# Axial row and column attention, then Gaussian-windowed row and column attention

A Trainium2 kernel in raw Bass, and a series of changes to it. Each change is traced through the code, then its result is given.

The kernel runs eight batches, each a 16 by 16 grid of 256-channel tokens, through a prologue, a `Fori` loop per engine and a tail. TensorE transposes the tokens, projects queries, keys and values and forms the products in eight PSUM banks. ScalarE and VectorE empty those banks, normalise, and split values into high and low `FP32R` parts. GpSimd does part of the SBUF elementwise work, and the sync and ScalarE queues issue the DMAs. The engines share no implicit order: counting semaphores, awaited in the loops at a value that grows with the batch index, order the handovers of banks and buffers.

## The inputs

The reference program's inputs, by name, type and shape:

~~~text
x: float32 [8, 16, 16, 256]
L0_conv_w_qkv0: float32 [256, 768]
L0_conv_w_out0: float32 [256, 256]
L0_conv_w_qkv1: float32 [256, 768]
L0_conv_w_out1: float32 [256, 256]
L1_conv_Wq: float32 [256, 256]
L1_conv_bq: float32 [256]
L1_conv_Wk: float32 [256, 256]
L1_conv_bk: float32 [256]
L1_conv_Wv: float32 [256, 256]
L1_conv_bv: float32 [256]
L1_conv_Wo: float32 [256, 256]
L1_conv_bo: float32 [256]
L1_conv_sigma: float32 [1]
~~~

## The kernel

This version passes the check below. Parts that the changes do not touch are left out, as marked.

~~~python
import concourse.bass as bass
from concourse import mybir
from contextlib import ExitStack
FP32 = mybir.dt.float32
FP32R = mybir.dt.float32r
INT32 = mybir.dt.int32
ALU = mybir.AluOpType
ACT = mybir.ActivationFunctionType
AX = mybir.AxisListType
BATCHES, SIDE, DIM = 8, 16, 256
TOKENS = SIDE * SIDE
P = 128
TT = TOKENS // P
CC = DIM // P
HEAD = 16
GROUP = 8
SQUARE = 32
GROUPS = SQUARE // GROUP
EPS = 1e-5
QUAD = 32
QUADS = P // QUAD
TILES = 2 * TT
PAIR = 32
PAIRS = P // PAIR
FOUR = 2 * PAIR
HALVES = P // FOUR
SEQS = P // SIDE
NEAR = SEQS // HALVES
FAR = 1.0e30
FEW = 2
STEPS = 8
WIDE = DIM + 2
BY_SYNC = SEQS - 2
def tile_of(n):
    return 1 - n // TT, n % TT
def build(nc, x, w_qkv0, w_out0, w_qkv1, w_out1, wq, bq, wk, bk, wv, bv, wo, bo, sigma, out):
    with ExitStack() as ctx:
        def sb(name, shape, dt=FP32):
            return ctx.enter_context(nc.sbuf_tensor(name, shape, dt))
        def sem(name):
            return ctx.enter_context(nc.semaphore(name))
# ... lines 42 to 91 left out
        coef = [sb(f"coef{k}", [P, 2, SQUARE]) for k in range(2)]
        rstd, nbias = [t[:, 0, :] for t in coef], [t[:, 1, :] for t in coef]
        xn = [sb(f"xn{k}", [P, CC, TOKENS]) for k in range(2)]
        xn_hi = [sb(f"xn_hi{k}", [P, CC, TOKENS], FP32R) for k in range(2)]
        xn_lo = [sb(f"xn_lo{k}", [P, CC, TOKENS], FP32R) for k in range(2)]
# ... lines 97 to 128 left out
        bank = [ctx.enter_context(nc.psum_tensor(f"bank{i}", [P, 512], FP32)) for i in range(8)]
# ... lines 130 to 141 left out
        proj_bank, q_bank = [bank[0], bank[2], bank[4], bank[5]], [bank[7], bank[0]]
        norm_bank = [bank[1], bank[6]]
        first_bank = [bank[0], bank[3]]
        fold_bank, values_fold_bank, first_q_bank = bank[7], bank[1], bank[7]
# ... lines 146 to 148 left out
        w_loaded = [sem(f"w_loaded{i}") for i in range(2)]
        qk_loaded, first_half_ready = sem("qk_loaded"), sem("first_half_ready")
        wout_loaded, l1_loaded, bias_loaded = sem("wout_loaded"), sem("l1_loaded"), sem("bias_loaded")
        iota_done, const_step, consts_ready = sem("iota_done"), sem("const_step"), sem("consts_ready")
        blank_ready = sem("blank_ready")
        head_ready = sem("head_ready")
        w_hi_done, w_split = sem("w_hi_done"), sem("w_split")
        fold_ready, fold_hi_done, fold_split = sem("fold_ready"), sem("fold_hi_done"), sem("fold_split")
        wot_ready, wot_done, bias_step = sem("wot_ready"), sem("wot_done"), sem("bias_step")
        r_split = sem("r_split")
        xt_ready = [sem(f"xt_ready{k}") for k in range(2)]
        norm_step = [sem(f"norm_step{k}") for k in range(2)]
        mv_cleared = sem("mv_cleared")
        var_ready = [sem(f"var_ready{k}") for k in range(2)]
        rstd_ready = [sem(f"rstd_ready{k}") for k in range(2)]
        coef_ready = [sem(f"coef_ready{k}") for k in range(2)]
        xn_ready = [sem(f"xn_ready{k}") for k in range(2)]
        xn_hi_done = [sem(f"xn_hi_done{k}") for k in range(2)]
        xn_split = [sem(f"xn_split{k}") for k in range(2)]
        res_loaded, turned = sem("res_loaded"), sem("turned")
        kv_proj, kv_taken = sem("kv_proj"), sem("kv_taken")
        v_cleared, v_placed = sem("v_cleared"), [sem(f"v_placed{axis}") for axis in range(2)]
        q_proj, q_taken = sem("q_proj"), sem("q_taken")
        pe_waited = sem("pe_waited")
        kv_ready, o_ready = sem("kv_ready"), sem("o_ready")
        kv_masked, kv_masked_act = sem("kv_masked"), sem("kv_masked_act")
        o_even_done, o_done, ot_ready = sem("o_even_done"), sem("o_done"), sem("ot_ready")
        o_hi_done, o_lo_done = sem("o_hi_done"), sem("o_lo_done")
        y_ready, x1_ready, x1b_ready = sem("y_ready"), sem("x1_ready"), sem("x1b_ready")
        t_ready, t_hi_done, t_lo_done = sem("t_ready"), sem("t_hi_done"), sem("t_lo_done")
        row_done = sem("row_done")
        vp_ready, vp_hi_done, vp_lo_done = sem("vp_ready"), sem("vp_hi_done"), sem("vp_lo_done")
        s_ready, logits_done, max_ready = sem("s_ready"), sem("logits_done"), sem("max_ready")
        exp_done, sums_inverted = sem("exp_done"), sem("sums_inverted")
        soft_step, attn_ready = sem("soft_step"), sem("attn_ready")
# ... lines 184 to 196 left out
        def by_axis(ap, axis):
            return ap.rearrange("p (h w) -> p w h", h=SIDE) if axis == 0 else ap.rearrange("p (h w) -> p h w", h=SIDE)
        LAST = BATCHES - 1
        block = ctx.enter_context(nc.Block())
        @block.sync
        def _(sp):
# ... lines 203 to 234 left out
            def batch(b, has_prev, next_batches):
                if next_batches >= 2:
                    next_x(b + 2)
                if next_batches >= 1:
                    place_v(b + 1, 1)
                    place_v(b + 1, 0, range(SEQS if next_batches >= 2 else BY_SYNC))
                    next_residual(b + 1)
                if has_prev:
# ... lines 243 to 257 left out
        def _(pool):
# ... lines 259 to 261 left out
            def turn(b):
# ... lines 263 to 265 left out
                for c in range(CC):
                    pool.tensor_tensor(xt_lo[:, c, :].rearrange("p (w h) -> p w h", w=SIDE), by_axis(xn[0][:, c, :], 0),
                                       by_axis(xn_hi[0][:, c, :].bitcast(FP32), 0), ALU.subtract)
                for c in range(CC):
# ... lines 270 to 299 left out
            def weights(b):
                pool.wait_ge(sums_inverted, b + 1)
                pool.tensor_tensor(attn[:, :, :], exp_col[:, :, :], inv_sum[:, 1, :].unsqueeze(2).broadcast_to([P, TT, TOKENS]), ALU.mult)
                pool.tensor_tensor(row_weights[:, :, :], exp_row[:, :, :], inv_sum[:, 0, :].unsqueeze(2).broadcast_to([P, TT, P]),
                                   ALU.mult).then_inc(soft_step, 1)
                pool.wait_ge(soft_step, b + 1)
                for t in range(TT):
# ... lines 307 to 324 left out
            for t in range(TT):
                pool.wait_ge(late_inverse, t + 1)
                pool.tensor_tensor(attn[:, t, :], exp_col[:, t, :], inv_sum[:, 1, t:t + 1].broadcast_to([P, TOKENS]), ALU.mult)
                pool.tensor_tensor(row_weights[:, t, :], exp_row[:, t, :], inv_sum[:, 0, t:t + 1].broadcast_to([P, P]), ALU.mult
                                   ).then_inc(soft_step, 1)
                pool.wait_ge(soft_step, LAST + t)
                own = attn[:, t, t * P:(t + 1) * P]
                last = pool.tensor_tensor(own, row_weights[:, t, :], own, ALU.add)
            last.then_inc(attn_ready, 1)
        @block.scalar
        def _(act):
            act.dma_start(x_in[:, 1, :], x_dram[0, P:TOKENS, :]).then_inc(x_half_loaded, 16)
            act.dma_start(wl1[:, 1, :, :], wk.rearrange("(c p) n -> p c n", p=P)).then_inc(qk_loaded, 16)
            for axis, w in ((1, w_qkv1), (0, w_qkv0)):
                act.dma_start(wqkv_in[:, axis, 1, :], w[P:DIM, :]).then_inc(w_loaded[axis], 16)
            act.dma_start(wl1[:, 2, :, :], wv.rearrange("(c p) n -> p c n", p=P)).then_inc(l1_loaded, 16)
            act.dma_start(wout_in[:, 1, :, :], w_out1.rearrange("(c p) n -> p c n", p=P)).then_inc(wout_loaded, 16)
            def normalise(k, b):
                act.wait_ge(coef_ready[k], b + 1)
                act.wait_ge(xn_split[k], b - 1 if k == 0 else b)
                if k == 0:
                    act.wait_ge(turned, b)
                for c in range(CC):
                    last = act.activation(xn[k][:, c, :], norm_bank[k][:, c * TOKENS:(c + 1) * TOKENS], ACT.Identity,
                                          bias=nbias[k][:, c:c + 1], scale=rstd[k][:, c:c + 1])
                last.then_inc(xn_ready[k], 1)
            def take_kv(b, i):
                axis, t = tile_of(i)
                src = proj_bank[i]
                act.wait_ge(kv_proj, TILES * b + i + 1)
                act.activation(k_v[:, axis, t, :, :].rearrange("p i d -> p (i d)"), src[:, :], ACT.Copy).then_inc(kv_taken, 1)
            def place_rest(b):
                act.wait_ge(kv_taken, TILES * (b + 1))
                for s in range(BY_SYNC, SEQS):
                    tokens = slice(s * SIDE, (s + 1) * SIDE)
                    act.dma_start(v_wide[tokens, 0, :, s % NEAR, :], k_v[tokens, 0, :, 1, :]).then_inc(v_placed[0], 16)
            def take_q(b, i, scale=1.0, bank=None):
                act.wait_ge(q_proj, 2 * b + i + 1)
                act.activation(q[:, 1 - i, :, :].rearrange("p c n -> p (c n)"), (bank or q_bank[i])[:, :], ACT.Copy, scale=scale).then_inc(q_taken, 1)
            def mask_kv(b, axis):
                act.wait_ge(kv_ready, 2 * b + 2 - axis)
                for head in range(FOUR // HEAD):
                    own = slice(head % 2 * HEAD, (head % 2 + 1) * HEAD)
                    last = act.activation(kv[axis][:, 1, :, :, :, head // 2, own].rearrange("p t c s e -> p (t c s) e"),
                                          kv_bank[1][:, :].rearrange("p (a e) -> p a e", e=PAIR)[:, :, own], ACT.Copy,
                                          scale=head_scale[:, head:head + 1])
                last.then_inc(kv_masked_act, 1)
            def take_even(b, axis):
                act.wait_ge(o_ready, 2 * b + 2 - axis)
                for r in range(HALVES):
                    src = qkv_bank[r][:, :].rearrange("p (m s a) -> p m s a", m=TT * CC, s=2)
                    act.activation(o_even[:, r, :, :], src[:, :, 0, :], ACT.Copy, scale=parity[:, 0:1]).then_inc(o_even_done, 1)
            def split_o(b, axis, banks=ot_bank):
                act.wait_ge(ot_ready, 2 * b + 2 - axis)
                for c in range(CC):
                    last = act.activation(by_axis(o_hi[:, axis, c, :], axis),
                                          banks[1 - axis][:, c * TOKENS:(c + 1) * TOKENS].rearrange("p (s i) -> p s i", s=SIDE), ACT.Copy)
                last.then_inc(o_hi_done, 1)
# ... lines 383 to 388 left out
            def split_attn(b, src=at_bank):
                act.wait_ge(at_ready, b + 1)
                act.activation(at_hi[:, :, :, :].rearrange("p j i q -> p (j i q)"), src[:, :], ACT.Copy).then_inc(at_hi_done, 1)
# ... lines 392 to 399 left out
            def attention(b):
                take_even(b, 1)
                high_t(b - 1)
                high_values(b - 1, 0)
                mask_kv(b, 0)
                high_values(b - 1, 1)
                take_even(b, 0)
                split_o(b, 1)
                take_kv(b + 1, 0)
                take_kv(b + 1, 1)
                split_o(b, 0)
                exponentials(b - 1, 0)
                exponentials(b - 1, 1)
                take_q(b + 1, 0)
            def project(b, far):
                if far:
                    normalise(0, b + 2)
                take_kv(b + 1, 2)
                take_kv(b + 1, 3)
                split_attn(b - 1)
                if not far:
                    place_rest(b + 1)
                take_q(b + 1, 1)
                mask_kv(b + 1, 1)
            def high_q(axis):
                act.wait_ge(w_loaded[axis], 32)
                act.activation(wqkv_hi[:, axis, :, 0:DIM], wqkv_in[:, axis, :, 0:DIM], ACT.Copy, scale=DIM ** -0.5)
            def high_kv(axis):
                act.activation(wqkv_hi[:, axis, :, DIM:3 * DIM], wqkv_in[:, axis, :, DIM:3 * DIM], ACT.Copy).then_inc(w_hi_done, 1)
            act.wait_ge(const_step, 1)
            act.activation(head_f[:, :], head_i[:, :], ACT.Copy).then_inc(head_ready, 1)
            def normalise_first():
                act.wait_ge(coef_ready[0], 1)
                act.activation(xn[0][:, 0, :], first_bank[0][:, 0:TOKENS], ACT.Identity,
                               bias=nbias[0][:, 0:1], scale=rstd[0][:, 0:1]).then_inc(xn_ready[0], 1)
            def place_first():
                act.wait_ge(v_cleared, 2)
                act.wait_ge(kv_taken, TT)
                for s in range(NEAR):
                    tokens = slice(s * SIDE, (s + 1) * SIDE)
                    act.dma_start(v_wide[tokens, 1, :, s % NEAR, :], k_v[tokens, 1, :, 1, :]).then_inc(v_placed[1], 16)
# ... lines 441 to 444 left out
            def high_fold(dst, step, src=y_bank):
                act.wait_ge(fold_ready, step)
                act.activation(dst[:, :, 0:DIM], src[:, :].rearrange("p (c n) -> p c n", c=CC), ACT.Copy).then_inc(fold_hi_done, 1)
# ... lines 448 to 465 left out
            take_q(0, 1, DIM ** -0.5, first_q_bank)
            high_out()
            take_even(0, 1)
            mask_kv(0, 0)
            normalise(0, 1)
            take_even(0, 0)
            split_o(0, 1)
            take_kv(1, 0)
            take_q(1, 0)
            take_kv(1, 1)
            split_o(0, 0)
            take_kv(1, 2)
            normalise(0, 2)
            take_kv(1, 3)
            high_fold(wvo_hi, 3, values_fold_bank)
            mask_kv(1, 1)
            take_q(1, 1)
            with act.Fori(1, LAST - 1) as b:
                attention(b)
                project(b, True)
            attention(LAST - 1)
            project(LAST - 1, False)
            take_even(LAST, 1)
            mask_kv(LAST, 0)
            split_o(LAST, 1, [bank[0], None])
            act.wait_ge(t_ready, LAST)
            for c in range(CC):
                last = act.activation(t_late[:, c, :], t_bank[:, c * TOKENS:(c + 1) * TOKENS], ACT.Identity, bias=c1[:, c:c + 1])
            last.then_inc(late_t_taken, 1)
            take_even(LAST, 0)
            act.wait_ge(ot_ready, 2 * BATCHES)
            act.activation(by_axis(o_last[:, 0, :], 0), bank[3][:, 0:TOKENS].rearrange("p (s i) -> p s i", s=SIDE), ACT.Copy
                           ).then_inc(last_o_taken, 1)
            for t in range(TT):
                act.wait_ge(vp_ready, TT * (LAST - 1) + t + 1)
                act.activation(vp_late[:, t, :], vp_banks[t][:, 0:DIM], ACT.Copy).then_inc(late_v_taken, 1)
            act.wait_ge(coef_ready[1], BATCHES)
            act.wait_ge(s_ready, TT * LAST)
            act.activation(xn[1][:, 0, :], last_x_bank[0][:, 0:TOKENS], ACT.Identity, bias=nbias[1][:, 0:1], scale=rstd[1][:, 0:1]
                           ).then_inc(last_norm, 1)
            act.wait_ge(last_norm, 1)
            act.activation(xn_hi[1][:, 0, :], xn[1][:, 0, :], ACT.Copy).then_inc(last_hi, 1)
            def late_exponentials(t):
                act.wait_ge(late_max, t + 1)
# ... lines 510 to 538 left out
        def _(dve):
# ... lines 540 to 558 left out
            def statistics(k, b, banks=None):
                banks = banks or [norm_bank[k]] * CC
                dve.wait_ge(xt_ready[k], b + 1)
                for c in range(CC):
                    last = dve.bn_stats(moments[k][:, c, :], banks[c][:, c * TOKENS:(c + 1) * TOKENS])
                last.then_inc(norm_step[k], 1)
                dve.wait_ge(norm_step[k], STEPS * b + 1)
                dve.memset(gate[:, :], 0.0)
                for c in range(CC):
                    last = dve.bn_aggr(mv[k][:, :, c], moments[k][:, c, :])
                last.then_inc(norm_step[k], 1)
            def group_variance(k, b):
                dve.wait_ge(norm_step[k], STEPS * b + 2)
                dve.transpose(turned_mv[k][:, 0:2, :], mv[k][:, :, :]).then_inc(norm_step[k], 1)
                dve.wait_ge(norm_step[k], STEPS * b + 3)
                dve.tensor_reduce(group_sum[k][:, :], turned_mv[k][:, 0, :].rearrange("p (g i) -> p g i", g=GROUPS), AX.X, ALU.add
                                  ).then_inc(norm_step[k], 1)
                dve.wait_ge(norm_step[k], STEPS * b + 4)
                dve.scalar_tensor_tensor(off_mean[k][:, :].rearrange("p (g i) -> p g i", g=GROUPS),
                                         group_sum[k][:, :].unsqueeze(2).broadcast_to([P, GROUPS, GROUP]), 1.0 / GROUP,
                                         turned_mv[k][:, 0, :].rearrange("p (g i) -> p g i", g=GROUPS), ALU.mult, ALU.subtract
                                         ).then_inc(norm_step[k], 1)
                dve.wait_ge(norm_step[k], STEPS * b + 5)
                dve.tensor_tensor(turned_mv[k][:, 2, :], off_mean[k][:, :], off_mean[k][:, :], ALU.mult).then_inc(norm_step[k], 1)
                dve.wait_ge(norm_step[k], STEPS * b + 6)
                dve.tensor_reduce(square_sum[k][:, :], turned_mv[k][:, 1:3, :].rearrange("p s (g i) -> p g s i", g=GROUPS), AX.XY, ALU.add
                                  ).then_inc(norm_step[k], 1)
                dve.wait_ge(norm_step[k], STEPS * b + 7)
                dve.tensor_scalar(var_eps[k][:, :], square_sum[k][:, :], 1.0 / GROUP, EPS, ALU.mult, ALU.add).then_inc(var_ready[k], 1)
            def coefficients(k, b):
                dve.wait_ge(rstd_ready[k], b + 1)
                dve.scalar_tensor_tensor(rstd_nbias[k][:, 1, :], group_sum[k][:, :], -1.0 / GROUP, rstd_nbias[k][:, 0, :], ALU.mult, ALU.mult
                                         ).then_inc(norm_step[k], 1)
                dve.wait_ge(norm_step[k], STEPS * b + STEPS)
                dve.transpose(coef[k][:, :, :], rstd_nbias[k][:, :, :].unsqueeze(3).broadcast_to([P, 2, GROUPS, GROUP])
                              ).then_inc(coef_ready[k], 1)
            def normalise_x1(b):
                dve.wait_ge(coef_ready[1], b + 1)
                for c in range(CC):
                    last = dve.tensor_scalar(xn[1][:, c, :], norm_bank[1][:, c * TOKENS:(c + 1) * TOKENS], rstd[1][:, c:c + 1],
                                             nbias[1][:, c:c + 1], ALU.mult, ALU.add)
                last.then_inc(xn_ready[1], 1)
            def split_xn(k, b):
                dve.wait_ge(xn_ready[k], b + 1)
                dve.tensor_copy(xn_hi[k][:, :, :], xn[k][:, :, :]).then_inc(xn_hi_done[k], 1)
                dve.wait_ge(xn_hi_done[k], b if k == 0 else b + 1)
                dve.tensor_tensor(xn_lo[k][:, :, :], xn[k][:, :, :], xn_hi[k][:, :, :].bitcast(FP32), ALU.subtract).then_inc(xn_split[k], 1)
            def mask_kv(b, axis):
                dve.wait_ge(kv_ready, 2 * b + 2 - axis)
                for pair in range(2):
                    last = dve.tensor_tensor(kv[axis][:, 0, :, :, :, pair, :].rearrange("p t c s e -> p (t c s) e"),
                                             kv_bank[0][:, :].rearrange("p (a e) -> p a e", e=PAIR),
                                             block_mask[:, pair * PAIR:(pair + 1) * PAIR].unsqueeze(1).broadcast_to([P, TT * CC * NEAR, PAIR]),
                                             ALU.mult)
                last.then_inc(kv_masked, 1)
            def take_odd(b, axis):
                for r in range(HALVES):
                    dve.wait_ge(o_even_done, 4 * b + 2 * (1 - axis) + r + 1)
                    src = qkv_bank[r][:, :].rearrange("p (m s a) -> p m s a", m=TT * CC, s=2)
                    last = dve.scalar_tensor_tensor(
                        o_tok[:, axis, :, :].rearrange("p t (c h a) -> p (t c) h a", c=CC, h=HALVES)[:, :, r, :],
                        src[:, :, 1, :], parity[:, 1:2], o_even[:, r, :, :], ALU.mult, ALU.add)
                last.then_inc(o_done, 1)
            def split_o(b, axis, banks=ot_bank):
                dve.wait_ge(o_hi_done, 2 * b + 2 - axis)
                for c in range(CC):
                    last = dve.tensor_tensor(by_axis(o_lo[:, axis, c, :], axis),
                                             banks[1 - axis][:, c * TOKENS:(c + 1) * TOKENS].rearrange("p (s i) -> p s i", s=SIDE),
                                             by_axis(o_hi[:, axis, c, :].bitcast(FP32), axis), ALU.subtract)
                last.then_inc(o_lo_done, 1)
# ... lines 629 to 663 left out
            def attention(b, far):
                take_odd(b, 1)
                low_t(b - 1)
                low_values(b - 1, 0)
                mask_kv(b, 0)
                low_values(b - 1, 1)
                logits(b - 1, 0, y_bank)
                logits(b - 1, 1, y_bank)
                take_odd(b, 0)
                split_o(b, 1)
                maxima(b - 1)
                if far:
                    statistics(0, b + 2)
                split_o(b, 0)
                if far:
                    group_variance(0, b + 2)
            def add_residual(b):
                dve.wait_ge(y_ready, b + 1)
                dve.wait_ge(res_loaded, 16 * (b + 1))
                dve.wait_ge(x1b_ready, b)
                dve.tensor_tensor(x1[:, :, :].rearrange("p t d -> p (t d)"), y_bank[:, :],
                                  x_res[:, :, :].rearrange("p t d -> p (t d)"), ALU.add).then_inc(x1_ready, 1)
            def project(b, far):
                invert_sums(b - 1)
                add_residual(b)
                if far:
                    coefficients(0, b + 2)
                statistics(1, b)
                group_variance(1, b)
                split_attn(b - 1)
                coefficients(1, b)
                normalise_x1(b)
                mask_kv(b + 1, 1)
                split_xn(1, b)
                final_sum(b - 1)
                if far:
                    dve.wait_ge(q_proj, 2 * (b + 1) + 1)
                    split_xn(0, b + 2)
            def low_qkv(axis):
                dve.wait_ge(w_hi_done, 2 - axis)
                dve.scalar_tensor_tensor(wqkv_lo[:, axis, :, 0:DIM], wqkv_in[:, axis, :, 0:DIM], DIM ** -0.5,
                                         wqkv_hi[:, axis, :, 0:DIM].bitcast(FP32), ALU.mult, ALU.subtract)
                dve.tensor_tensor(wqkv_lo[:, axis, :, DIM:3 * DIM], wqkv_in[:, axis, :, DIM:3 * DIM],
                                  wqkv_hi[:, axis, :, DIM:3 * DIM].bitcast(FP32), ALU.subtract).then_inc(w_split, 1)
            def low_out():
                dve.wait_ge(w_hi_done, 3)
                dve.tensor_tensor(wout_lo[:, :, :, :].rearrange("p a c n -> p (a c n)"), wout_in[:, :, :, :].rearrange("p a c n -> p (a c n)"),
                                  wout_hi[:, :, :, :].rearrange("p a c n -> p (a c n)").bitcast(FP32), ALU.subtract).then_inc(w_split, 1)
            def low_fold(lo, hi, step, src=y_bank):
# ... lines 713 to 718 left out
            def take_columns():
                dve.wait_ge(fold_ready, 2)
                const(dve.tensor_copy(r_col[:, :], fold_bank[:, DIM:DIM + CC]))
                dve.tensor_copy(c1[:, :], fold_bank[:, DIM + CC:DIM + 2 * CC]).then_inc(bias_step, 1)
                dve.tensor_copy(s0[:, :], fold_bank[:, DIM + 2 * CC:DIM + 2 * CC + 1]).then_inc(bias_step, 1)
                dve.tensor_tensor(bias_out[:, :], fold_bank[:, 0:DIM], bo_row[:, :], ALU.add).then_inc(bias_step, 1)
# ... lines 725 to 730 left out
            def make_mask(i):
                mask, width, along, mine, across, same = masks[i]
                outside, dist = scratch[:, 0, 0:width], scratch[:, 1, 0:width]
                const(dve.tensor_scalar(dist, ji[:, along, 0:width], mine, None, ALU.subtract))
                dve.tensor_tensor(dist, dist, dist, ALU.mult)
                const(dve.tensor_scalar(outside, ji[:, across, 0:width], same, -FAR, ALU.not_equal, ALU.mult))
                const(dve.scalar_tensor_tensor(mask, dist, neg_gw[:, :], outside, ALU.mult, ALU.add))
            statistics(0, 0, first_bank)
            group_variance(0, 0)
# ... lines 740 to 744 left out
            const(dve.tensor_copy(parity[:, 1:2], par_i[:, :]))
            dve.tensor_scalar(parity[:, 0:1], parity[:, 1:2], -1.0, 1.0, ALU.mult, ALU.add).then_inc(consts_ready, 1)
            coefficients(0, 0)
            dve.wait_ge(coef_ready[0], 1)
            dve.tensor_scalar(xn[0][:, 1, :], first_bank[1][:, TOKENS:2 * TOKENS], rstd[0][:, 1:2], nbias[0][:, 1:2],
                              ALU.mult, ALU.add).then_inc(first_half_ready, 1)
            dve.wait_ge(first_half_ready, 1)
            dve.wait_ge(xn_ready[0], 1)
            for c in (1, 0):
                last = dve.tensor_copy(xt_first[:, c, :].rearrange("p (w h) -> p w h", w=SIDE), by_axis(xn[0][:, c, :], 0))
            last.then_inc(turned, 1)
            low_qkv(1)
# ... lines 757 to 761 left out
            for c in range(CC):
                dve.tensor_scalar(bq_rep[:, c, :], scratch[:, 0, 0:P], bias_in[:, 0, c:c + 1], None, ALU.mult)
                last = dve.tensor_scalar(bv2_rep[:, c, :], scratch[:, 0, 0:P], bias_in[:, 2, c:c + 1], 2.0, ALU.mult, ALU.mult)
            last.then_inc(bias_step, 1)
            dve.wait_ge(bias_step, 2)
            const(dve.tensor_tensor(neg_gw[:, :], sig[:, :], sig[:, :], ALU.mult))
            const(dve.tensor_scalar(neg_gw[:, :], neg_gw[:, :], -2.0, None, ALU.mult))
            dve.reciprocal(neg_gw[:, :], neg_gw[:, :])
            for t in range(TT):
                last = dve.tensor_scalar(hcol[:, t:t + 1], pi[:, 1:2], float(t * SIDE // TT), None, ALU.add)
            const(last)
            masks = [(row_mask[:, :], P, 2, pi[:, 2:3], 1, pi[:, 1:2])]
            masks += [(col_mask[:, t, :], TOKENS, 1, hcol[:, t:t + 1], 2, pi[:, 2:3]) for t in range(TT)]
            make_mask(0)
            take_wo()
            make_mask(1)
            mask_kv(0, 1)
            statistics(0, 1)
            group_variance(0, 1)
            take_odd(0, 1)
            mask_kv(0, 0)
            coefficients(0, 1)
            split_xn(0, 1)
            take_odd(0, 0)
            take_columns()
            split_o(0, 1)
            low_out()
            split_o(0, 0)
            statistics(0, 2)
            group_variance(0, 2)
            coefficients(0, 2)
            add_residual(0)
            dve.wait_ge(kv_proj, TILES + TT)
            split_xn(0, 2)
            statistics(1, 0)
            group_variance(1, 0)
            make_mask(2)
            coefficients(1, 0)
            normalise_x1(0)
            low_values_weights()
            mask_kv(1, 1)
            split_xn(1, 0)
            with dve.Fori(1, LAST - 1) as b:
                attention(b, True)
                project(b, True)
            attention(LAST - 1, False)
            project(LAST - 1, False)
            take_odd(LAST, 1)
            mask_kv(LAST, 0)
            split_o(LAST, 1, [bank[0], None])
            take_odd(LAST, 0)
            dve.wait_ge(ot_ready, 2 * BATCHES)
            dve.tensor_copy(by_axis(o_last[:, 1, :], 0), bank[4][:, TOKENS:2 * TOKENS].rearrange("p (s i) -> p s i", s=SIDE)
                            ).then_inc(last_o_taken, 1)
            def late_row_term(t):
                dve.wait_ge(late_v_taken, t + 1)
                dve.tensor_scalar(row_term[:, t:t + 1], vp_banks[t][:, DIM:DIM + 1], s0[:, :], None, ALU.add).then_inc(row_done, 1)
            def late_logits(t):
                dve.wait_ge(row_done, TT * (LAST - 1) + t + 1)
                dve.wait_ge(s_ready, TT * (LAST - 1) + t + 1)
                s_part = late_s_bank[t][:, t * TOKENS:(t + 1) * TOKENS]
                dve.scalar_tensor_tensor(log_row[:, t, :], s_part[:, t * P:(t + 1) * P], row_term[:, t:t + 1], row_mask[:, :], ALU.add, ALU.add)
                dve.scalar_tensor_tensor(log_col[:, t, :], s_part, row_term[:, t:t + 1], col_mask[:, t, :], ALU.add, ALU.add
                                         ).then_inc(logits_done, 1)
            def late_maxima(t):
                dve.wait_ge(logits_done, TT * (LAST - 1) + t + 1)
                dve.tensor_reduce(neg_max[:, 0, t:t + 1], log_row[:, t, :], AX.X, ALU.max, negate=True)
                dve.tensor_reduce(neg_max[:, 1, t:t + 1], log_col[:, t, :], AX.X, ALU.max, negate=True).then_inc(late_max, 1)
            def late_invert(t):
                dve.wait_ge(late_exp, t + 1)
                dve.reciprocal(inv_sum[:, :, t], exp_sum[:, :, t]).then_inc(late_inverse, 1)
            late_row_term(0)
            dve.wait_ge(y_ready, BATCHES)
            dve.wait_ge(res_loaded, 16 * BATCHES)
            dve.wait_ge(x1b_ready, LAST)
            for t, done in ((0, x1_half), (1, x1_ready)):
                dve.tensor_tensor(x1[:, t, :], last_y_bank[:, t * DIM:(t + 1) * DIM], x_res[:, t, :], ALU.add).then_inc(done, 1)
            statistics(1, LAST, last_x_bank)
            group_variance(1, LAST)
            late_logits(0)
            coefficients(1, LAST)
            dve.wait_ge(coef_ready[1], BATCHES)
            dve.wait_ge(s_ready, TT * LAST)
            dve.tensor_scalar(xn[1][:, 1, :], last_x_bank[1][:, TOKENS:2 * TOKENS], rstd[1][:, 1:2], nbias[1][:, 1:2],
                              ALU.mult, ALU.add).then_inc(last_split, 1)
            dve.wait_ge(last_split, 1)
            dve.tensor_copy(xn_hi[1][:, 1, :], xn[1][:, 1, :]).then_inc(last_split, 1)
            dve.wait_ge(last_split, 2)
            dve.tensor_tensor(xn_lo[1][:, 1, :], xn[1][:, 1, :], xn_hi[1][:, 1, :].bitcast(FP32), ALU.subtract).then_inc(last_split, 1)
            dve.wait_ge(last_hi, 1)
            dve.tensor_tensor(xn_lo[1][:, 0, :], xn[1][:, 0, :], xn_hi[1][:, 0, :].bitcast(FP32), ALU.subtract).then_inc(last_split, 1)
            late_maxima(0)
            late_row_term(1)
            late_logits(1)
            late_invert(0)
            dve.wait_ge(last_t_ready, 2)
            dve.tensor_scalar(t_last[:, 1, :], last_t_bank[1][:, TOKENS:2 * TOKENS], c1[:, 1:2], None, ALU.add).then_inc(last_t_taken, 1)
            late_maxima(1)
            def last_logits_of(t):
                dve.wait_ge(last_v_taken, t + 1)
                dve.tensor_scalar(row_term[:, t:t + 1], vp_banks[t][:, DIM:DIM + 1], s0[:, :], None, ALU.add).then_inc(row_done, 1)
                dve.wait_ge(row_done, TT * LAST + t + 1)
                dve.wait_ge(s_ready, TT * LAST + t + 1)
                s_part = last_s_bank[t][:, 0:TOKENS]
                dve.scalar_tensor_tensor(log_row_last[:, t, :], s_part[:, t * P:(t + 1) * P], row_term[:, t:t + 1], row_mask[:, :],
                                         ALU.add, ALU.add).then_inc(last_logits, 1)
                dve.scalar_tensor_tensor(log_col_last[:, t, :], s_part, row_term[:, t:t + 1], col_mask[:, t, :],
                                         ALU.add, ALU.add).then_inc(last_logits, 1)
                dve.wait_ge(last_logits, 2 * t + 1)
# ... lines 871 to 876 left out
            for t in range(TT):
                dve.wait_ge(last_exp, t + 1)
                dve.reciprocal(inv_sum_last[:, :, t], exp_sum_last[:, :, t]).then_inc(last_inverse, 1)
                dve.wait_ge(last_inverse, t + 1)
                dve.tensor_scalar(attn_last[:, t, :], exp_col_last[:, t, :], inv_sum_last[:, 1, t:t + 1], None, ALU.mult).then_inc(last_scaled, 1)
                dve.wait_ge(last_scaled, t + 1)
                own = attn_last[:, t, t * P:(t + 1) * P]
                dve.scalar_tensor_tensor(own, exp_row_last[:, t, :], inv_sum_last[:, 0, t:t + 1], own, ALU.mult, ALU.add
                                         ).then_inc(last_weights_ready, 1)
            def last_sum(t):
# ... lines 887 to 893 left out
        def _(pe):
# ... lines 895 to 900 left out
            def transpose_tokens(src, dst):
# ... lines 902 to 905 left out
                return last
            def keep_busy(count, source=ident, dst=bank[5]):
                for i in range(count):
                    pe.matmul(dst[:, (i % 4) * P:(i % 4 + 1) * P], source[:, 0:P], source[:, 0:P], start=True, stop=True)
            def project_kv(b, i):
# ... lines 911 to 913 left out
                if i == TT:
                    pe.wait_ge(turned, b + 1)
                hi, lo = (xt_hi, xt_lo) if axis == 0 else (xn_hi[0], xn_lo[0])
                product(proj_bank[i][:, :],
                        [((hi[:, c, t * P:(t + 1) * P], lo[:, c, t * P:(t + 1) * P]),
                          (wqkv_hi[:, axis, c, DIM:3 * DIM], wqkv_lo[:, axis, c, DIM:3 * DIM])) for c in range(CC)]
                        ).then_inc(kv_proj, 1)
            def project_q(b, i):
                axis = 1 - i
                hi, lo = (xt_hi, xt_lo) if axis == 0 else (xn_hi[0], xn_lo[0])
                for m in range(CC):
                    last = product(q_bank[i][:, m * TOKENS:(m + 1) * TOKENS],
# ... lines 926 to 944 left out
            def queries(b, axis):
# ... lines 946 to 948 left out
                if axis == 1:
                    pe.wait_ge(kv_taken, TILES * (b + 1))
                else:
                    pe.wait_ge(o_done, 2 * b + 1)
                carry()
# ... lines 954 to 1013 left out
            def transpose_wo():
                pe.wait_ge(l1_loaded, 2 * 16)
                pe.wait_ge(fold_split, 1)
                for e in range(CC):
                    for o in range(CC):
                        last = pe.transpose(y_bank[:, e * DIM + o * P:e * DIM + (o + 1) * P], wl1[:, 3, o, e * P:(e + 1) * P], ident[:, :])
                last.then_inc(wot_ready, 1)
# ... lines 1021 to 1034 left out
            def fold_values(m):
                pe.wait_ge(xn_ready[0], 3)
                for e in range(CC):
                    last = pe.matmul(values_fold_bank[:, m * DIM:(m + 1) * DIM], wl1[:, 2, e, m * P:(m + 1) * P], wo_t[:, e, :],
# ... lines 1039 to 1041 left out
            def transpose_x(b):
                pe.wait_ge(x_loaded, 16 * (b + 1))
                transpose_tokens(x_in, norm_bank[0]).then_inc(xt_ready[0], 1)
            def attention(b, far):
                queries(b, 1)
# ... lines 1047 to 1066 left out
            def transpose_x1(b):
                pe.wait_ge(x1_ready, b + 1)
                transpose_tokens(x1, norm_bank[1]).then_inc(xt_ready[1], 1)
            def project(b, far):
                project_kv(b + 1, 2)
                transpose_x1(b)
                project_kv(b + 1, 3)
                pe.wait_ge(q_taken, 2 * (b + 1) + 1)
                transpose_weights(b - 1)
                pe.wait_ge(kv_taken, TILES * (b + 1) + 1)
                project_q(b + 1, 1)
                key_value(b + 1, 1)
                if far:
                    pe.wait_ge(xn_ready[0], b + 3)
                weighted_values(b - 1, 0)
                weighted_values(b - 1, 1)
# ... lines 1083 to 1094 left out
            def fold_g(m, e):
                return pe.matmul(y_bank[:, m * DIM:(m + 1) * DIM], wl1[:, 0, e, m * P:(m + 1) * P], wl1[:, 1, e, :],
                                 start=(e == 0), stop=(e == CC - 1))
            def first_kv(i):
                axis, t = tile_of(i)
                x_first = xt_first if axis == 0 else xn[0]
                if i == 0:
                    pe.wait_ge(w_loaded[1], 32)
                    pe.wait_ge(xn_ready[0], 1)
                    pe.wait_ge(first_half_ready, 1)
                if i == TT:
                    pe.wait_ge(w_loaded[0], 32)
                    pe.wait_ge(turned, 1)
                plain(proj_bank[i][:, :], [(x_first[:, c, t * P:(t + 1) * P], wqkv_in[:, axis, c, DIM:3 * DIM]) for c in range(CC)]
                      ).then_inc(kv_proj, 1)
            def first_q(i):
                axis = 1 - i
                x_first = xt_first if axis == 0 else xn[0]
                for m in range(CC):
                    last = plain(first_q_bank[:, m * TOKENS:(m + 1) * TOKENS],
                                 [(wqkv_in[:, axis, c, m * P:(m + 1) * P], x_first[:, c, :]) for c in range(CC)])
                last.then_inc(q_proj, 1)
            pe.wait_ge(blank_ready, 1)
            keep_busy(5, scratch[:, 1, :])
            transpose_first()
            keep_busy(6)
            pe.wait_ge(qk_loaded, 2 * 16)
            for m in range(CC):
                for e in range(CC):
                    last = fold_g(m, e)
            last.then_inc(fold_ready, 1)
            for i in range(TILES):
                first_kv(i)
            transpose_wo()
            first_q(0)
            key_value(0, 1)
            pe.wait_ge(q_taken, 1)
            first_q(1)
            transpose_x(1)
            queries(0, 1)
            pe.wait_ge(bias_step, 2)
            pe.wait_ge(q_taken, 2)
            fold_columns(0, 0, 1)
            key_value(0, 0)
            fold_columns(1, 1, 0)
            fold_scalar()
            queries(0, 0)
            transpose_output(0, 1)
            fold_row()
# ... lines 1144 to 1174 left out
            def plain_scores(t, t_plain, dst):
                for c in range(CC):
                    last = pe.matmul(dst, t_plain[:, c, t * P:(t + 1) * P], xn[1][:, c, :], start=(c == 0), stop=(c == CC - 1))
                last.then_inc(s_ready, 1)
            def late_weighted_values(i):
# ... lines 1180 to 1207 left out
            for t, done in ((0, x1_half), (1, x1_ready)):
                pe.wait_ge(done, 1 if t == 0 else BATCHES)
                for c in range(CC):
                    last = pe.transpose(last_x_bank[c][:, c * TOKENS + t * P:c * TOKENS + (t + 1) * P], x1[:, t, c * P:(c + 1) * P], ident[:, :])
            last.then_inc(xt_ready[1], 1)
            values(LAST - 1, 1)
            plain_scores(1, t_late, late_s_bank[1][:, TOKENS:2 * TOKENS])
            keep_busy(8)
            pe.wait_ge(last_split, 2)
            pe.wait_ge(last_hi, 1)
# ... lines 1218 to 1243 left out
            plain_scores(1, t_last, last_s_bank[1][:, 0:TOKENS])
            keep_busy(4)
            pe.wait_ge(attn_ready, LAST)
            for j in range(TT):
                for i in range(TT):
                    last = pe.transpose(late_at_bank[:, (j * TT + i) * P:(j * TT + i + 1) * P], attn[:, i, j * P:(j + 1) * P], ident[:, :])
            last.then_inc(at_ready, 1)
            keep_busy(2)
            pe.wait_ge(last_v_taken, TT)
            pe.wait_ge(row_done, TT * BATCHES)
# ... lines 1254 to 1260 left out
_INS = ['x', 'L0_conv_w_qkv0', 'L0_conv_w_out0', 'L0_conv_w_qkv1', 'L0_conv_w_out1', 'L1_conv_Wq', 'L1_conv_bq',
        'L1_conv_Wk', 'L1_conv_bk', 'L1_conv_Wv', 'L1_conv_bv', 'L1_conv_Wo', 'L1_conv_bo', 'L1_conv_sigma']
_OUTS = [((8, 16, 16, 256), 'float32')]
def kernel(**inputs):
# ... lines 1265 to 1270 left out
    for name in _INS:
        a = _np.ascontiguousarray(inputs[name])
        arrays[f"in_{name}_dram"] = a
        args.append(nc.dram_tensor(f"in_{name}_dram", a.shape, _mybir.dt.from_np(a.dtype), kind="ExternalInput").ap())
    for i, (shape, dtype) in enumerate(_OUTS):
        dt = _mybir.dt.from_np(_np.dtype(dtype))
        args.append(nc.dram_tensor(f"out_{i}_dram", shape, dt, kind="ExternalOutput").ap())
# ... lines 1278 to 1281 left out
~~~

## The check

Each version is built for the chip and then run in the instruction-level simulator with its race detector on. The run must end, and the outputs must be finite and agree with the reference within bounds. A version can fail by a data race (a PSUM bank conflict among them), a semaphore race, a deadlock, NaN or inf, wrong values, a read of memory that it has not written, or a refusal by the build. The simulator fills memory that was never written with NaN and refuses most reads of bytes that still belong to an earlier tile.

## Change 1, to the kernel above

This one passes the check and is taken as given; a later change starts from it.

~~~diff
--- before.py
+++ after.py
@@ -420,6 +420,7 @@
                 if not far:
                     place_rest(b + 1)
                 take_q(b + 1, 1)
+                normalise(1, b)
                 mask_kv(b + 1, 1)
             def high_q(axis):
                 act.wait_ge(w_loaded[axis], 32)
@@ -480,6 +481,7 @@
             high_fold(wvo_hi, 3, values_fold_bank)
             mask_kv(1, 1)
             take_q(1, 1)
+            normalise(1, 0)
             with act.Fori(1, LAST - 1) as b:
                 attention(b)
                 project(b, True)
@@ -592,12 +594,6 @@
                 dve.wait_ge(norm_step[k], STEPS * b + STEPS)
                 dve.transpose(coef[k][:, :, :], rstd_nbias[k][:, :, :].unsqueeze(3).broadcast_to([P, 2, GROUPS, GROUP])
                               ).then_inc(coef_ready[k], 1)
-            def normalise_x1(b):
-                dve.wait_ge(coef_ready[1], b + 1)
-                for c in range(CC):
-                    last = dve.tensor_scalar(xn[1][:, c, :], norm_bank[1][:, c * TOKENS:(c + 1) * TOKENS], rstd[1][:, c:c + 1],
-                                             nbias[1][:, c:c + 1], ALU.mult, ALU.add)
-                last.then_inc(xn_ready[1], 1)
             def split_xn(k, b):
                 dve.wait_ge(xn_ready[k], b + 1)
                 dve.tensor_copy(xn_hi[k][:, :, :], xn[k][:, :, :]).then_inc(xn_hi_done[k], 1)
@@ -692,7 +688,6 @@
                 group_variance(1, b)
                 split_attn(b - 1)
                 coefficients(1, b)
-                normalise_x1(b)
                 mask_kv(b + 1, 1)
                 split_xn(1, b)
                 final_sum(b - 1)
@@ -786,9 +781,9 @@
             take_columns()
             split_o(0, 1)
             low_out()
-            split_o(0, 0)
             statistics(0, 2)
             group_variance(0, 2)
+            split_o(0, 0)
             coefficients(0, 2)
             add_residual(0)
             dve.wait_ge(kv_proj, TILES + TT)
@@ -797,7 +792,6 @@
             group_variance(1, 0)
             make_mask(2)
             coefficients(1, 0)
-            normalise_x1(0)
             low_values_weights()
             mask_kv(1, 1)
             split_xn(1, 0)
@@ -840,6 +834,7 @@
             group_variance(1, LAST)
             late_logits(0)
             coefficients(1, LAST)
+            late_maxima(0)
             dve.wait_ge(coef_ready[1], BATCHES)
             dve.wait_ge(s_ready, TT * LAST)
             dve.tensor_scalar(xn[1][:, 1, :], last_x_bank[1][:, TOKENS:2 * TOKENS], rstd[1][:, 1:2], nbias[1][:, 1:2],
@@ -850,7 +845,6 @@
             dve.tensor_tensor(xn_lo[1][:, 1, :], xn[1][:, 1, :], xn_hi[1][:, 1, :].bitcast(FP32), ALU.subtract).then_inc(last_split, 1)
             dve.wait_ge(last_hi, 1)
             dve.tensor_tensor(xn_lo[1][:, 0, :], xn[1][:, 0, :], xn_hi[1][:, 0, :].bitcast(FP32), ALU.subtract).then_inc(last_split, 1)
-            late_maxima(0)
             late_row_term(1)
             late_logits(1)
             late_invert(0)
@@ -1123,6 +1117,7 @@
                 for e in range(CC):
                     last = fold_g(m, e)
             last.then_inc(fold_ready, 1)
+            keep_busy(8)
             for i in range(TILES):
                 first_kv(i)
             transpose_wo()
~~~

## Change 2, on top of change 1

~~~diff
--- before.py
+++ after.py
@@ -1117,7 +1117,6 @@
                 for e in range(CC):
                     last = fold_g(m, e)
             last.then_inc(fold_ready, 1)
-            keep_busy(8)
             for i in range(TILES):
                 first_kv(i)
             transpose_wo()
~~~

The change removes the `keep_busy(8)` call that TensorE issued between the last `fold_g` and the first `first_kv`. Two things are to be checked: whether the waits in `first_kv(0)` on their own cover every earlier read of `first_bank[0]`, which shares `bank[0]` with `proj_bank[0]`, and whether `first_kv(3)` fills `proj_bank[3]` independently of what was left in `bank[5]`.

`first_bank[0]` and `proj_bank[0]` are both `bank[0]`. VectorE reads it with the first `bn_stats` of `statistics(0, 0, first_bank)`, and ScalarE reads it with the activation in `normalise_first`. That activation stands behind `act.wait_ge(coef_ready[0], 1)`. VectorE raises `coef_ready[0]` in `coefficients(0, 0)`, which its strict FIFO queue holds behind the `bn_stats` and the wait on `norm_step[0]`. The activation raises `xn_ready[0]` when it completes, and `first_kv(0)` has `pe.wait_ge(xn_ready[0], 1)`. That wait covers both reads, and the removed matmuls carried no wait and no increment.

`proj_bank[3]` is `bank[5]`. `keep_busy(6)` remains and writes its four 128-column blocks with `start=True`, the sixth matmul landing in columns 128 to 255. By the Trainium skill's PSUM page each such matmul clears the bank's written bits, so only those columns keep theirs. The printed kernel, stated to pass, gives `first_kv(3)` exactly this state from the same TensorE stream. A first matmul that accumulated would add the nonzero product of `ident` there. It therefore overwrites.

Verdict: it passes the check.

Result: the version passed the check.

## Change 3, to the kernel above

~~~diff
--- before.py
+++ after.py
@@ -480,6 +480,7 @@
             high_fold(wvo_hi, 3, values_fold_bank)
             mask_kv(1, 1)
             take_q(1, 1)
+            normalise(1, 0)
             with act.Fori(1, LAST - 1) as b:
                 attention(b)
                 project(b, True)
~~~

The change adds a ScalarE call `normalise(1, 0)` before the main loop and leaves VectorE's `normalise_x1(0)` in place. Two things are to be checked: whether the ScalarE and VectorE accesses to `xn[1]` and `norm_bank[1]` for batch 0 are ordered by semaphores, and whether `xn_ready[1]` reaches the count `b + 1` awaited in `split_xn(1, b)` only when batch `b` of `xn[1]` is complete.

`coefficients(1, 0)` raises `coef_ready[1]` to 1. VectorE's `normalise_x1(0)` waits for that count, reads both halves of `norm_bank[1]`, which is `bank[6]`, with two `tensor_scalar` instructions, and writes `xn[1]`. ScalarE's `normalise(1, 0)` waits for the same `coef_ready[1]` count and for `xn_split[1]` at 0, which holds from the start. The wait on `turned` is for `k == 0` only.

Neither ScalarE wait covers VectorE's reads, whose completion shows first in `xn_ready[1]`, and `normalise_x1` awaits nothing from ScalarE. So the activation on columns 0 to 255 can run beside the VectorE read of columns 256 to 511. Both span all 128 partitions. The Trainium skill's PSUM page counts two engines on one bank and quadrant as a collision, reads against reads and disjoint columns included.

`xn_ready[1]` also gets two increments for batch 0, so the 2 that `split_xn(1, 1)` awaits is there before batch 1 is written. That second fault lies further down VectorE's stream, inside the loop, so the unordered reads of `bank[6]` are met first.

Verdict: it fails with a data race.

Result: the version failed with a data race.

~~~text
PsumBankConflict: PSUM bank conflict (core 0): Activation READ(bank6) and the earlier DVE READ(bank6) both use PSUM bank 6, partitions 0-31, and nothing orders them: the earlier instruction is DVE instruction #123 and engine Activation is only synchronized with DVE instructions through #121. Two engines may not access one 2048-byte PSUM bank within the same 32-partition quadrant at the same time, reads included and whether or not their bytes overlap (here partitions 0-127 on DVE and 0-127 on Activation): the bank is one single-ported RAM per partition and the hardware does not arbitrate. On trn2 the NEFF runs to completion and NRT reports TRAINIUM_NC_ERROR_TYPE_PSUM_COLLISION (NRT_EXEC_COMPLETED_WITH_ERR, code 1004), a colliding read can return corrupted data and a colliding Activation or DVE write is mostly dropped; measured for every pairing of a PE write, an Activation read or write and a DVE read or write in one block, clean across quadrants and across banks. Order the two with a semaphore wait, or put them on different banks. (neuron-cc's scheduler fences such pairs, in a pass concourse does not run; Tile serializes the accesses to each PSUM bank.)
[cut]
~~~

## Change 4, to the kernel above

This one passes the check and is taken as given; later changes start from it.

~~~diff
--- before.py
+++ after.py
@@ -786,9 +786,9 @@
             take_columns()
             split_o(0, 1)
             low_out()
-            split_o(0, 0)
             statistics(0, 2)
             group_variance(0, 2)
+            split_o(0, 0)
             coefficients(0, 2)
             add_residual(0)
             dve.wait_ge(kv_proj, TILES + TT)
@@ -1123,6 +1123,7 @@
                 for e in range(CC):
                     last = fold_g(m, e)
             last.then_inc(fold_ready, 1)
+            keep_busy(8)
             for i in range(TILES):
                 first_kv(i)
             transpose_wo()
~~~

## Change 5, on top of change 4

~~~diff
--- before.py
+++ after.py
@@ -163,6 +163,7 @@
         rstd_ready = [sem(f"rstd_ready{k}") for k in range(2)]
         coef_ready = [sem(f"coef_ready{k}") for k in range(2)]
         xn_ready = [sem(f"xn_ready{k}") for k in range(2)]
+        xn_second_half = sem("xn_second_half")
         xn_hi_done = [sem(f"xn_hi_done{k}") for k in range(2)]
         xn_split = [sem(f"xn_split{k}") for k in range(2)]
         res_loaded, turned = sem("res_loaded"), sem("turned")
@@ -786,9 +787,9 @@
             take_columns()
             split_o(0, 1)
             low_out()
+            split_o(0, 0)
             statistics(0, 2)
             group_variance(0, 2)
-            split_o(0, 0)
             coefficients(0, 2)
             add_residual(0)
             dve.wait_ge(kv_proj, TILES + TT)
~~~

The change puts VectorE's `split_o(0, 0)` back ahead of `statistics(0, 2)` and `group_variance(0, 2)`, and allocates a semaphore `xn_second_half` that no instruction uses. Two things are to be checked: whether `o_hi_done` reaches 2 without needing anything that `statistics(0, 2)` or `group_variance(0, 2)` signals, and whether the kernel's semaphores, `xn_second_half` included, fit in the number the core has.

`split_o(0, 0)` on VectorE waits for `o_hi_done` at 2. ScalarE raises it once in `split_o(0, 1)` and once in `split_o(0, 0)`. `statistics(0, 2)` and `group_variance(0, 2)` raise `norm_step[0]` to 23 and `var_ready[0]` to 3, which serve `coefficients(0, 2)` and its `coef_ready[0]` of 3. ScalarE awaits that 3 in `normalise(0, 2)`, behind its `split_o(0, 0)`; the earlier `normalise(0, 1)` needs only 2, from `coefficients(0, 1)`.

The remaining input is `ot_ready` at 2 from TensorE. VectorE's calls now stand in the printed kernel's order, and that kernel, stated to pass, reaches this count with VectorE held at `split_o(0, 0)`. TensorE differs from it only by `keep_busy(8)`, eight matmuls with no wait, so the count still comes.

The printed allocations create 74 semaphores, and printed lines use 22 further names. `xn_second_half` makes the visible count 97, where the Trainium skill's architecture page gives 256 per NeuronCore, of which some are reserved. No instruction waits on the new one, and the others are reached through their own handles.

Verdict: it passes the check.

Result: the version passed the check.
